# A change to a kernel

A Trainium2 kernel in raw Bass. Each change is traced through the code before it is run; then its result is given, and at the end why.

## The inputs

The reference program's inputs, by name, type and shape:

~~~text
x: float32 [6250, 256]
src: int32 [100000]
dst: int32 [100000]
edge_weight: float32 [100000]
L0_gnn_W_l: float32 [256, 256]
L0_gnn_b_l: float32 [256]
L0_gnn_W_r: float32 [256, 256]
L0_gnn_b_r: float32 [256]
L0_gnn_att: float32 [8, 32]
L0_gnn_bias: float32 [256]
L0_ffn_Wg: float32 [256, 8]
L0_ffn_bg: float32 [8]
L0_ffn_W1: float32 [8, 256, 512]
L0_ffn_b1: float32 [8, 512]
L0_ffn_W2: float32 [8, 512, 256]
L0_ffn_b2: float32 [8, 256]
~~~

## The kernel

This version passes the check below. Parts that the changes do not touch are left out, as marked.

~~~python
from contextlib import ExitStack
import concourse.bass as bass
from concourse import mybir
F32 = mybir.dt.float32
BF16 = mybir.dt.bfloat16
I32 = mybir.dt.int32
U32 = mybir.dt.uint32
ALU = mybir.AluOpType
ACT = mybir.ActivationFunctionType
AX = mybir.AxisListType
P = 128
N, D = 6250, 256
E = 100000
H, C = 8, 32
EXPERTS, HID = 8, 512
KD = D // P
KH = HID // P
SLOPE = 0.2
EPS = 1e-5
NT = 50
NODE_TILES = -(-N // P)
ET = -(-E // P)
# ... lines 23 to 25 left out
BLOCKS = P // H
U = ITEMS // BLOCKS
SCAN = U * P
PAD_DST = NODE_TILES * P - 1
BIG = 1e30
SLOT_TILES = -(-((2 * N + EXPERTS * (P - 1)) // P) // 4) * 4
TINY_WEIGHT = 1e-19
class Chain:
    def __init__(self, eng, sem, base=0):
        self.eng, self.sem, self.base, self.n = eng, sem, base, 0
# ... lines 36 to 44 left out
UN = 4
# ... lines 46 to 51 left out
    def slot(self, ring):
        return self.c % ring
    def turn(self, ring):
        return self.i * (UN // ring) + self.c // ring
def wait(eng, sem, value):
    if not (isinstance(value, int) and value <= 0):
        eng.wait_ge(sem, value)
def pipeline(eng, steps, stages):
    most, least = max(a for a, _ in stages), min(a for a, _ in stages)
    def at(i, c):
        for by, stage in stages:
            g = Step(i, c + by)
            if not isinstance(i, int) or 0 <= g.n < steps:
                stage(g)
    turns = (steps - max(most, 0)) // UN
    for c in range(-most, UN):
        at(0, c)
    with eng.Fori(1, turns) as i:
        for c in range(UN):
            at(i, c)
    for c in range(turns * UN, steps - least):
        at(0, c)
def build(nc, x, src, dst, edge_weight, W_l, b_l, W_r, b_r, att, bias, Wg, bg, W1, b1, W2, b2, out):
    with ExitStack() as whole:
        def keep(name, shape, dt=F32):
            return whole.enter_context(nc.sbuf_tensor(name, shape, dt))
        def dram(name, shape, dt=F32):
            return nc.dram_tensor(name, shape, dt, kind="Internal").ap()
        d = dict(
            src=dram("src_tiles", (ET, P), I32), dst=dram("dst_tiles", (ET, P), I32),
# ... lines 82 to 87 left out
            slots_in=dram("slots_in", (SLOT_TILES * P, D)), slots_out=dram("slots_out", (SLOT_TILES * P, D)),
        )
        s = dict(
            ident=keep("ident", [P, P]), identb=keep("identb", [P, P], BF16),
            iota=keep("iota_row", [P, P]), ones=keep("ones_row", [1, P]),
            X=keep("X", [P, NT, D]),
            slot_of=keep("slot_of", [P, NT, 2], I32), tile_expert=keep("tile_expert", [1, P], I32),
        )
        constants(nc, s)
        with ExitStack() as graph:
            def held(name, shape, dt=F32):
                s[name] = graph.enter_context(nc.sbuf_tensor(name, shape, dt))
            held("jrow", [1, QI * P], I32)
            held("dl", [P, QI * P])
# ... lines 102 to 117 stand in the diff
    with nc.Block() as block:
        @block.gpsimd
        def _(pool):
            nc.gpsimd.memset(s["ident"][:, :], 0.0).then_inc(set_, 1)
            nc.gpsimd.memset(s["identb"][:, :], 0.0).then_inc(set_, 1)
            nc.gpsimd.memset(s["ones"][:, :], 1.0)
            nc.gpsimd.iota(s["iota"][:, :], [[1, P]], base=0, channel_multiplier=0,
                           allow_small_or_imprecise_dtypes=True).then_inc(ramp, 1)
            pool.wait_ge(set_, 2)
            for m in ("ident", "identb"):
# ... lines 128 to 140 stand in the diff
    with ExitStack() as scope:
        def sb(name, shape, dt=F32):
            return scope.enter_context(nc.sbuf_tensor(name, shape, dt))
# ... lines 144 to 150 stand in the diff
        count = sb("count", [1, ET])
        cum = sb("cum", [1, ET])
# ... lines 153 to 167 left out
        ps = scope.enter_context(nc.psum_tensor("ps_spread", [P, 4, 512], F32))
        pt = scope.enter_context(nc.psum_tensor("ps_turn", [P, 2, 512], F32))
        half = ET // 2
# ... lines 171 to 177 stand in the diff
                nc.gpsimd.memset(pad_k[:, :], -2.0).then_inc(pads_set, 1)
                nc.gpsimd.memset(one[:, :], 1.0).then_inc(pads_set, 1)
# ... lines 180 to 182 left out
                pool.wait_ge(padded, 16 * 6)
                for q in range(QI):
                    for i, (rows, table) in enumerate(((rows_d, "dst"), (rows_s, "src"), (rows_w, "weight"))):
# ... lines 186 to 190 left out
            def _(sp):
                flat = {k: d[k].rearrange("t p -> (t p)") for k in ("src", "dst", "weight")}
                for k, a in (("src", src), ("dst", dst), ("weight", edge_weight)):
                    sp.dma_start(flat[k][0:E].rearrange("(a b) -> a b", a=16),
                                 a.rearrange("(a b) -> a b", a=16)).then_inc(padded, 16)
                sp.wait_ge(pads_set, 5)
                for k, pad in (("src", pad_s), ("dst", pad_d), ("weight", pad_w)):
                    sp.dma_start(flat[k][E:EPAD].rearrange("(a b) -> a b", a=1), pad[:, :]).then_inc(padded, 16)
                sp.dma_start(d["key"][0:1, :], pad_k[:, :]).then_inc(stored, 16)
                sp.wait_ge(padded, 16 * 6)
                for i, at in ((0, 0), (1, P - 1)):
                    sp.dma_start(ends[:, i:i + 1, :].rearrange("a i t -> a (i t)"),
                                 d["dst"][:, at:at + 1].rearrange("t o -> o t"),
                                 allow_slow_non_contiguous=True).then_inc(ends_in, 16)
                sp.wait_ge(items_done, 1)
                sp.dma_start(d["node_tile"].rearrange("(q p) o -> p (q o)", p=P), j_idx[:, :],
                             allow_slow_non_contiguous=True).then_inc(stored, 16)
# ... lines 208 to 213 left out
                sp.dma_start(s["jrow"][:, :], d["node_tile"].rearrange("n o -> o n"),
                             allow_slow_non_contiguous=True).then_inc(row_in, 16)
# ... lines 216 to 222 left out
            def _(pe):
                pe.wait_ge(ends_done, 1)
                for a in range(2):
                    for b in range(2):
                        last = nc.tensor.matmul(ps[:, 2 * a + b, 0:half], s["ones"][0:1, :],
                                                offs[0:1, a, b * half:(b + 1) * half], start=True, stop=True)
                last.then_inc(spread, 1)
                for i in range(2 * QI):
                    pe.wait_ge(local_done, 1 if i < QI else 3)
                    if i >= 2:
                        pe.wait_ge(turned_copied, i - 1)
                    from_ = local if i < QI else sf
# ... lines 235 to 251 stand in the diff
                v.wait_ge(ends_in, 32)
                step(nc.vector.tensor_scalar(tile_i[:, :, :], ends[:, :, :], 7, None, ALU.logical_shift_right))
# ... lines 254 to 304 left out
def moments(nc, v, step, stats, mv, std, X, sqrt_ready, sqrt_done):
    for i in range(NT):
        last = nc.vector.bn_stats(stats[:, i, :], X[:, i, :])
    step(last)
    for i in range(NT):
        last = nc.vector.bn_aggr(mv[:, i, :], stats[:, i, :])
    step(last)
# ... lines 312 to 320 stand in the diff
    middle, less_middle, low, residual = sem("p_middle"), sem("p_less_middle"), sem("p_low"), sem("p_residual")
    stored = [sem(f"left_stored{i}") for i in range(4)]
    with ExitStack() as scope:
        def sb(name, shape, dt=F32):
            return scope.enter_context(nc.sbuf_tensor(name, shape, dt))
        X = s["X"]
        W = sb("p_W", [P, KD, 2 * D])
# ... lines 328 to 330 left out
        xT = sb("p_xT", [P, 2, KD * P])
        y = sb("p_y", [P, 4, 2 * D])
# ... lines 333 to 340 stand in the diff
            return s["right"][:, bass.ds(g.n, 1), c, :].rearrange("p a f -> p (a f)")
# ... lines 342 to 348 stand in the diff
                    nc.gpsimd.tensor_tensor(row(g), row(g), bb[:, 2 * D:3 * D], ALU.add).then_inc(residual, 1)
# ... lines 350 to 358 stand in the diff
                    sp.dma_start(bb[:, i * D:(i + 1) * D], b.partition_broadcast(P)).then_inc(w_in, 16)
                def store(g):
                    wait(sp, biased, g.n + 1)
                    sp.dma_start(d["left"][bass.ds(g.n * P, P), :], y[:, g.slot(4), 0:D]).then_inc(stored[g.slot(4)], 16)
                pipeline(sp, NT, [(0, store)])
                for k in range(4):
                    sp.wait_ge(stored[k], 16 * len(range(k, NT, 4)))
            @block.vector
            def _(v):
                step = Chain(v, dve)
                v.wait_ge(x_in, 32)
                moments(nc, v, step, stats, mv, std, X, sqrt_ready, sqrt_done)
                v.wait_ge(w_in, 80)
                def norm(g):
                    wait(v, turned, g.n - 1)
                    nc.vector.tensor_scalar(xn[:, g.slot(2), :], row(g), mv[:, bass.ds(g.n, 1), 0],
                                            std[:, 2, bass.ds(g.n, 1)], ALU.subtract, ALU.mult).then_inc(normed, 1)
                def add_biases(g):
                    wait(v, projected, g.n + 1)
                    wait(v, stored[g.slot(4)], g.turn(4) * 16)
                    wait(v, less_high, g.n - 3)
                    nc.vector.tensor_tensor(y[:, g.slot(4), :], py[:, g.slot(2), :], bb[:, 0:2 * D],
                                            ALU.add).then_inc(biased, 1)
# ... lines 382 to 394 left out
            def _(act):
                act.wait_ge(sqrt_ready, 1)
                nc.scalar.activation(std[:, 1, :], std[:, 0, :], ACT.Sqrt).then_inc(sqrt_done, 1)
                def copy_turned(g):
                    wait(act, turned, g.n + 1)
                    wait(act, projected, g.n - 1)
                    nc.scalar.activation(xT[:, g.slot(2), :], pt[:, g.slot(2), 0:KD * P], ACT.Copy).then_inc(turned_copied, 1)
                def copy_high(g):
                    wait(act, biased, g.n + 1)
# ... lines 404 to 429 left out
G = 4
# ... lines 431 to 435 left out
def scores(nc, d, s, att):
    sem = nc.alloc_semaphore
# ... lines 438 to 443 left out
    turned, turned_copied, scored, kept = sem("g_turned"), sem("g_turned_copied"), sem("g_scored"), sem("g_kept")
    with ExitStack() as scope:
        def sb(name, shape, dt=F32):
            return scope.enter_context(nc.sbuf_tensor(name, shape, dt))
# ... lines 448 to 461 left out
        with nc.Block() as block:
# ... lines 463 to 521 left out
            def _(act):
# ... lines 523 to 527 left out
                def copy_turned(g):
                    wait(act, turned, g.n + 1)
                    wait(act, scored, g.n - 1)
                    nc.scalar.activation(LT[:, g.slot(2), :], p_T[:, :], ACT.Copy).then_inc(turned_copied, 1)
                def keep_scores(g):
                    wait(act, scored, g.n + 1)
                    nc.scalar.activation(s["alpha"][:, bass.ds(g.n * G, G), :],
                                         p_a[:, 0:G * H].rearrange("p (n h) -> p n h", n=G), ACT.Copy).then_inc(kept, 1)
                pipeline(act, GROUPS, [(2, copy_hot), (0, copy_turned), (-1, keep_scores)])
            @block.tensor
            def _(pe):
                pe.wait_ge(att_in, 16 * H)
# ... lines 540 to 545 left out
                regs = [nc.tensor.alloc_register(f"right_tile{n}") for n in range(G)]
# ... lines 547 to 557 left out
                def turn_leaked(g):
                    wait(pe, leaked, g.n + 1)
                    wait(pe, turned_copied, g.n)
# ... lines 561 to 563 left out
                    last.then_inc(turned, 1)
                def score(g):
                    wait(pe, turned_copied, g.n + 1)
                    wait(pe, kept, g.n)
                    for n in range(G):
                        for h in range(KD):
                            at = (n * KD + h) * P
                            last = nc.tensor.matmul(p_a[:, n * H:(n + 1) * H], LT[:, g.slot(2), at:at + P], attm[:, h, :],
                                                    start=(h == 0), stop=(h == KD - 1))
                    last.then_inc(scored, 1)
                pipeline(pe, GROUPS, [(2, turn_hot), (1, spread_rows), (0, turn_leaked), (-1, score)])
BY = 4
def segment_softmax(nc, d, s):
    sem = nc.alloc_semaphore
    inputs_in, ends_in, spreads = sem("m_inputs_in"), sem("m_ends_in"), sem("m_spreads")
    last_spread, last_copied = sem("m_last_spread"), sem("m_last_copied")
# ... lines 580 to 585 stand in the diff
            return scope.enter_context(nc.sbuf_tensor(name, shape, dt))
# ... lines 587 to 592 stand in the diff
        carry = sb("m_carry", [P, 2])
        flat = sb("m_flat", [P, 2, BY * P])
        with nc.sbuf_tensor("m_logs", [BLOCKS, SCAN], F32) as logs, \
                nc.sbuf_tensor("m_breaks", [BLOCKS, SCAN + 1], BF16) as breaks:
# ... lines 597 to 599 left out
        pt = scope.enter_context(nc.psum_tensor("m_pt", [P, 2, BY * P], F32))
        pb = scope.enter_context(nc.psum_tensor("m_pb", [P, 2, BY * P], F32))
        pr = scope.enter_context(nc.psum_tensor("m_pr", [P, 512], F32))
        turns = U // BY
        by_block = s["alpha"][:, :, :].rearrange("p (b u) h -> p u h b", b=BLOCKS)
        def of_turn(tensor, g):
            return tensor[:, bass.ds(g.n * (BY * P), BY * P)]
        with nc.Block() as block:
            @block.sync
            def _(sp):
                sp.dma_start(breaks[:, 0:SCAN], d["breaks"][0:BLOCKS * SCAN, :]
                             .rearrange("(b e) o -> b (e o)", b=BLOCKS)).then_inc(inputs_in, 16)
                sp.dma_start(breaks[:, SCAN:SCAN + 1], d["breaks"][SCAN:SCAN + (BLOCKS - 1) * SCAN + 1, :][::SCAN, :],
                             allow_slow_non_contiguous=True).then_inc(inputs_in, 16)
                sp.dma_start(logs[:, :], d["log_weight"][0:ITEMS, :].rearrange("(b u) e -> b (u e)", b=BLOCKS)
                             ).then_inc(inputs_in, 16)
                for i, at in enumerate((1, SCAN)):
# ... lines 617 to 622 stand in the diff
                for to, from_ in ((to_heads, "ident"), (to_heads_b, "identb")):
                    nc.vector.tensor_copy(to[:, :].rearrange("p (h b) -> p h b", h=H),
                                          s[from_][0:BLOCKS, 0:BLOCKS].unsqueeze(1)
                                          .to_broadcast([BLOCKS, H, BLOCKS])).then_inc(spreads, 1)
                def flatten(g):
                    wait(v, turned, g.n - 1)
                    nc.vector.tensor_copy(flat[:, g.slot(2), :].rearrange("p (u h b) -> p u h b", u=BY, h=H),
                                          by_block[:, bass.ds(g.n * BY, BY), :, :]).then_inc(flattened, 1)
                def copy_breaks(g):
                    wait(v, turned, g.n + 1)
# ... lines 633 to 687 left out
            def _(act):
                def copy_scores(g):
                    wait(act, turned, g.n + 1)
                    nc.scalar.activation(of_turn(A, g), pt[:, g.slot(2), :], ACT.Copy).then_inc(scores_copied, 1)
                pipeline(act, turns, [(0, copy_scores)])
                nc.scalar.preload_act_table_set("natural_log_exp_and_others")
                def exp(g):
                    wait(act, shifted, g.n + 1)
                    nc.scalar.activation(flat[:, g.slot(2), :], flat[:, g.slot(2), :], ACT.Exp).then_inc(expd, 1)
                pipeline(act, turns, [(0, exp)])
            @block.tensor
            def _(pe):
                pe.wait_ge(spreads, 2)
                pe.wait_ge(inputs_in, 48)
                def turn(g):
# ... lines 703 to 710 left out
                    last.then_inc(turned, 1)
# ... lines 712 to 718 left out
                        last = nc.tensor.matmul(pr[0:1, c * P:(c + 1) * P], ends[:, c:c + 1], s["ident"][:, :],
                                                start=True, stop=True)
# ... lines 721 to 723 left out
                def turn_back(g):
                    wait(pe, expd, g.n + 1)
                    wait(pe, back_copied, g.n - 1)
                    for n in range(BY):
                        last = nc.tensor.transpose(pt[:, g.slot(2), n * P:(n + 1) * P],
                                                   flat[:, g.slot(2), n * P:(n + 1) * P], s["ident"][:, :])
                    last.then_inc(back, 1)
                pipeline(pe, turns, [(0, turn_back)])
def aggregate(nc, d, s):
    sem = nc.alloc_semaphore
    loaded = [sem(f"a_loaded{i}") for i in range(RING)]
    cleared, distance, hot = sem("a_cleared"), sem("a_distance"), sem("a_hot")
    weighted_pool, weighted_dve, weights_put = sem("a_weighted_pool"), sem("a_weighted_dve"), sem("a_weights_put")
    summed, added = sem("a_summed"), sem("a_added")
    with ExitStack() as scope:
        def sb(name, shape, dt=F32):
            return scope.enter_context(nc.sbuf_tensor(name, shape, dt))
# ... lines 741 to 743 left out
        W = sb("a_W", [P, 2, G, D + H])
        unit = sb("a_unit", [P, 1])
        acc = s["acc"]
        ps = scope.enter_context(nc.psum_tensor("a_ps", [P, 2, G, 512], F32))
        def weigh_item(eng, g, n, h0, h1):
            return eng.tensor_tensor(
                W[:, g.slot(2), n, h0 * C:h1 * C].rearrange("p (h c) -> p h c", c=C),
                rows[:, g.slot(RING), n, h0 * C:h1 * C].rearrange("p (h c) -> p h c", c=C),
                s["alpha"][:, bass.ds(g.n * G + n, 1), h0:h1].rearrange("p a h -> p (a h)")
                .unsqueeze(2).to_broadcast([P, h1 - h0, C]), ALU.mult)
        with nc.Block() as block:
# ... lines 755 to 767 stand in the diff
                def load(g):
                    r = g.slot(RING)
                    wait(sp, weighted_pool, g.n - (RING - 1))
                    wait(sp, weighted_dve, g.n - (RING - 1))
                    sp.dma_start(rows[:, r, :, :].rearrange("p g f -> p (g f)"),
                                 d["rows"][bass.ds(g.n, 1), :, :].rearrange("a p f -> (a p) f")).then_inc(loaded[r], 16)
                pipeline(sp, GROUPS, [(0, load)])
            @block.scalar
            def _(act):
                act.wait_ge(cleared, 1)
                def distances(g):
                    wait(act, hot, g.n - 1)
                    for n in range(G):
                        last = nc.scalar.activation(far[:, g.slot(2), n, :], s["iota"][:, :], ACT.Abs,
                                                    bias=s["dl"][:, bass.ds(g.n * G + n, 1)], scale=-1.0)
                    last.then_inc(distance, 1)
                def one_hot(g):
                    wait(act, distance, g.n + 1)
                    wait(act, summed, g.n - 1)
                    nc.scalar.activation(hots[:, g.slot(2), :, :], far[:, g.slot(2), :, :], ACT.Relu,
                                         bias=unit[:, 0:1], scale=-1.0).then_inc(hot, 1)
                    nc.scalar.activation(W[:, g.slot(2), :, D:D + H], s["alpha"][:, bass.ds(g.n * G, G), :],
                                         ACT.Copy).then_inc(weights_put, 1)
# ... lines 791 to 797 stand in the diff
                    def stage(g):
                        if n == 0:
                            if g.c % UN == 0:
# ... lines 801 to 812 stand in the diff
                        ins = weigh_item(nc.vector, g, G // 2 + n // 2, h0, h0 + H // 2)
                        if n == G - 1:
                            ins.then_inc(weighted_dve, 1)
# ... lines 816 to 822 stand in the diff
                def sum_(g):
                    wait(pe, weighted_pool, g.n + 1)
# ... lines 825 to 831 stand in the diff
                    last.then_inc(summed, 1)
                pipeline(pe, GROUPS, [(0, sum_)])
def route(nc, s, Wg, bg):
    sem = nc.alloc_semaphore
    gate_in, dve, inverted, divided, added = sem("r_gate_in"), sem("dve_route"), sem("r_inverted"), sem("r_divided"), sem("r_added")
    sqrt_ready, sqrt_done, listed = sem("r_sqrt_ready"), sem("r_sqrt_done"), sem("r_listed")
    normed, turned, turned_copied, gated = sem("r_normed"), sem("r_turned"), sem("r_turned_copied"), sem("r_gated")
    consts, masked, counted = sem("r_consts"), sem("r_masked"), sem("r_counted")
    with ExitStack() as scope:
        def sb(name, shape, dt=F32):
            return scope.enter_context(nc.sbuf_tensor(name, shape, dt))
        X, acc = s["X"], s["acc"]
# ... lines 844 to 847 left out
        xT = sb("r_xT", [P, 2, KD * P])
        staged = sb("r_staged", [P, 2, D])
        before, every = sb("r_before", [P, P]), sb("r_every", [P, P])
# ... lines 851 to 854 left out
        best, which = sb("r_best", [P, NT]), sb("r_which", [P, NT])
# ... lines 856 to 861 left out
        slot = sb("r_slot", [P, NT, EXPERTS])
# ... lines 863 to 869 left out
        with nc.Block() as block:
            @block.gpsimd
            def _(pool):
# ... lines 873 to 889 left out
            def _(sp):
                sp.dma_start(wg[:, :, :], Wg.rearrange("(k p) e -> p k e", p=P)).then_inc(gate_in, 16)
                sp.dma_start(bgb[:, :], bg.partition_broadcast(P)).then_inc(gate_in, 16)
# ... lines 893 to 901 left out
                def add(g):
                    wait(v, divided, g.n + 1)
                    nc.vector.tensor_tensor(row(g), row(g), sums(g), ALU.add).then_inc(added, 1)
# ... lines 905 to 954 left out
                step(nc.vector.tensor_copy(s["tile_expert"][:, :], expert_f[:, :]))
            @block.scalar
            def _(act):
                act.wait_ge(sqrt_ready, 1)
                nc.scalar.activation(std[:, 1, :], std[:, 0, :], ACT.Sqrt).then_inc(sqrt_done, 1)
                def copy_turned(g):
                    wait(act, turned, g.n + 1)
                    wait(act, gated, g.n - 1)
                    nc.scalar.activation(xT[:, g.slot(2), :], pt[:, g.slot(2), 0:KD * P], ACT.Copy).then_inc(turned_copied, 1)
                def stage(g):
                    wait(act, normed, g.n + 1)
                    wait(act, turned, g.n - 1)
                    nc.scalar.activation(staged[:, g.slot(2), :], acc[:, bass.ds(g.n, 1), 0:D]
                                         .rearrange("p a f -> p (a f)"), ACT.Copy).then_inc(listed, 1)
                pipeline(act, NT, [(1, stage), (0, copy_turned)])
            @block.tensor
            def _(pe):
                pe.wait_ge(gate_in, 32)
                def turn(g):
                    wait(pe, listed, g.n + 1)
                    wait(pe, turned_copied, g.n - 1)
# ... lines 976 to 978 left out
                    last.then_inc(turned, 1)
                def gate(g):
                    wait(pe, turned_copied, g.n + 1)
                    for h in range(KD):
                        last = nc.tensor.matmul(pg[:, bass.ds(g.n, 1), :].rearrange("p a e -> p (a e)"),
                                                xT[:, g.slot(2), h * P:(h + 1) * P], wg[:, h, :],
                                                start=(h == 0), stop=(h == KD - 1))
                    last.then_inc(gated, 1)
                pipeline(pe, NT, [(1, turn), (0, gate)])
                pe.wait_ge(consts, 6)
                pe.wait_ge(masked, 1)
                for a, m in enumerate((before, every)):
# ... lines 991 to 998 stand in the diff
    rest = N - last_tile * P
    with nc.sbuf_tensor("s_word", [P, 1], F32) as word, nc.sbuf_tensor("s_rows", [P, 4, D], F32) as rows, nc.sbuf_tensor("s_idx", [P, 4, 2], I32) as idx, \
            nc.Block() as block:
        @block.gpsimd
        def _(pool):
# ... lines 1004 to 1015 left out
            send(Step(0, last_tile), rest)
# ... lines 1017 to 1019 left out
        def _(v):
            def copy(g):
                r = g.slot(4)
                wait(v, sent[r], g.turn(4) * 32)
                nc.vector.tensor_copy(rows[:, r, :], s["acc"][:, bass.ds(g.n, 1), 0:D]
                                      .rearrange("p a f -> p (a f)")).then_inc(copied, 1)
# ... lines 1026 to 1066 stand in the diff
                    sp.dma_start(x[:, r, :], d["slots_in"][bass.ds(g.n * P, P), :]).then_inc(loaded[r], 16)
                def store(g):
                    r = g.slot(4)
                    wait(sp, done, g.n + 1)
                    sp.dma_start(d["slots_out"][bass.ds(g.n * P, P), :], y[:, r, :]).then_inc(stored[r], 16)
# ... lines 1072 to 1115 stand in the diff
                    for k in range(KD):
                        last = nc.tensor.transpose(pt[:, g.slot(2), k * P:(k + 1) * P],
# ... lines 1118 to 1149 stand in the diff
    fetched = [sem(f"c_fetched{i}") for i in range(4)]
    stored = sem("c_stored")
    last_tile = NODE_TILES - 1
    rest = N - last_tile * P
    with nc.sbuf_tensor("c_rows", [P, 4, 2, D], F32) as rows, nc.sbuf_tensor("c_idx", [P, 4, 2], I32) as idx, \
            nc.sbuf_tensor("c_sum", [P, 2, D], F32) as both, nc.Block() as block:
        @block.gpsimd
        def _(pool):
            def fetch(g):
                r = g.slot(4)
                wait(pool, fetched[r], g.turn(4) * 32)
# ... lines 1161 to 1173 left out
        def _(v):
            def add(g):
                r = g.slot(4)
                xi = s["X"][:, bass.ds(g.n, 1), :].rearrange("p a f -> p (a f)")
                wait(v, fetched[r], (g.turn(4) + 1) * 32)
                wait(v, added, g.n - 1)
                nc.vector.tensor_tensor(both[:, g.slot(2), :], rows[:, r, 0, :], rows[:, r, 1, :], ALU.add).then_inc(first, 1)
                wait(v, first, g.n + 1)
                nc.vector.tensor_tensor(xi, xi, both[:, g.slot(2), :], ALU.add).then_inc(added, 1)
            pipeline(v, NODE_TILES, [(0, add)])
        @block.sync
        def _(sp):
            by = 8
            for t in range(0, last_tile, by):
                sp.wait_ge(added, t + by)
                sp.dma_start(out[t * P:(t + by) * P, :].rearrange("(t p) f -> p t f", p=P),
                             s["X"][:, t:t + by, :]).then_inc(stored, 16)
            sp.wait_ge(added, NODE_TILES)
            sp.dma_start(out[last_tile * P:N, :], s["X"][0:rest, last_tile, :]).then_inc(stored, 16)
            sp.wait_ge(stored, 16 * (last_tile // by + 1))
# ... lines 1194 to 1208 left out
~~~

## The check

Each version is built for the chip and then run in the instruction-level simulator with its race detector on. The run must end, and the outputs must be finite and agree with the reference within bounds. A version can fail by a data race, a semaphore race, a deadlock, NaN or inf, wrong values, a read of memory that it has not written, or a refusal by the build. The simulator fills memory that was never written with NaN and refuses most reads of bytes that still belong to an earlier tile. The race detector takes semaphore waits and drains, with what follows from them, as order. Queue order serves between TensorE's matmuls and transposes, except in the row-tile case below; on another engine it does not order a compute instruction's write after an earlier compute instruction's read, whatever the distance. It also counts as data races, when nothing orders them, two engines on one PSUM bank and 32-partition quadrant, reads included; two matmuls from different row tiles of one tiling mode into one bank and quadrant; and two Pool instructions in which different Q7 cores both read or both write the same 16 partitions, the cores being counted from each operand's start partition. A wait on an engine's compute instruction covers its earlier compute instructions. Most reads of SBUF or PSUM bytes last written under another tensor's name are refused, padding included.

## Change 1, to the kernel above

~~~diff
--- before.py
+++ after.py
@@ -102,16 +102,19 @@
             held("alpha", [P, ITEMS, H])
             with ExitStack() as scope:
                 s["srcs"] = scope.enter_context(nc.sbuf_tensor("item_src", [P, QI * P], I32))
-                schedule(nc, d, s, src, dst, edge_weight)
+                schedule(nc, d, s, x, src, dst, edge_weight)
                 s["right"] = scope.enter_context(nc.sbuf_tensor("right_rows", [P, NT, 3, D], BF16))
-                project(nc, d, s, x, W_l, b_l, W_r, b_r, bias)
+                project(nc, d, s, W_l, b_l, W_r, b_r, bias)
                 scores(nc, d, s, att)
             segment_softmax(nc, d, s)
             held("acc", [P, NT, D + H])
             aggregate(nc, d, s)
             route(nc, s, Wg, bg)
-            spread_tokens(nc, d, s)
-        experts(nc, d, s, W1, b1, W2, b2)
+            with nc.sbuf_tensor("w1", [P, EXPERTS, KD, HID], F32) as s["w1"], \
+                    nc.sbuf_tensor("w2", [P, EXPERTS, KH, D], F32) as s["w2"], \
+                    nc.sbuf_tensor("b1_column", [P, EXPERTS, KH], F32) as s["b1"]:
+                spread_tokens(nc, d, s, W1, b1, W2)
+        experts(nc, d, s, b2)
         combine(nc, d, s, out)
 def constants(nc, s):
     set_, ramp = nc.alloc_semaphore("const_set"), nc.alloc_semaphore("const_ramp")
@@ -128,13 +131,13 @@
                 nc.gpsimd.affine_select(out=s[m][:, :], in_=s[m][:, :], compare_op=ALU.not_equal, fill=1.0,
                                         base=0, pattern=[[-1, P]], channel_multiplier=1).then_inc(ramp, 1)
             pool.wait_ge(ramp, 3)
-def schedule(nc, d, s, src, dst, edge_weight):
+def schedule(nc, d, s, x, src, dst, edge_weight):
     sem = nc.alloc_semaphore
     pads_set, padded, ends_in, ends_done = sem("pads_set"), sem("padded"), sem("ends_in"), sem("ends_done")
     spread, spread_copied, items_done = sem("spread"), sem("spread_copied"), sem("items_done")
     gathered = [sem(f"gathered{i}") for i in range(3)]
     local_done, turned, turned_copied = sem("local_done"), sem("turned"), sem("turned_copied")
-    zero_set, zeroed = sem("zero_set"), sem("zeroed")
+    cleared, s["x_in"] = sem("x_cleared"), sem("x_in")
     keys_back, floored, logged = sem("keys_back"), sem("weights_floored"), sem("weights_logged")
     weights_done, breaks_done = sem("weights_done"), sem("breaks_done")
     stored, row_in, dve, numbered = sem("stored"), sem("row_in"), sem("dve_schedule"), sem("numbered")
@@ -144,7 +147,6 @@
         npad = EPAD - E
         pad_d, pad_s, pad_w = sb("pad_d", [1, npad], I32), sb("pad_s", [1, npad], I32), sb("pad_w", [1, npad])
         pad_k = sb("pad_k", [1, 1])
-        zero = sb("zero", [P, 4 * D])
         ends = sb("ends", [1, 2, ET], I32)
         tile_i = sb("tile_i", [1, 2, ET], I32)
         tile_f = sb("tile_f", [1, 2, ET])
@@ -171,7 +173,7 @@
         with nc.Block() as block:
             @block.gpsimd
             def _(pool):
-                nc.gpsimd.memset(zero[:, :], 0.0).then_inc(zero_set, 1)
+                nc.gpsimd.memset(s["X"][:, N // P:NT, :], 0.0).then_inc(cleared, 1)
                 nc.gpsimd.memset(pad_d[:, :], PAD_DST).then_inc(pads_set, 1)
                 nc.gpsimd.memset(pad_s[:, :], 0).then_inc(pads_set, 1)
                 nc.gpsimd.memset(pad_w[:, :], 1.0).then_inc(pads_set, 1)
@@ -235,17 +237,17 @@
                     nc.tensor.transpose(pt[:, i % 2, 0:P], from_[:, i % QI, :], s["ident"][:, :]).then_inc(turned, 1)
             @block.scalar
             def _(act):
-                act.wait_ge(zero_set, 1)
-                for t in range(0, SLOT_TILES, 4):
-                    act.dma_start(d["slots_in"][t * P:(t + 4) * P, :].rearrange("(p a) f -> p (a f)", a=4),
-                                  zero[:, :]).then_inc(zeroed, 16)
+                full = N // P
+                act.wait_ge(padded, 16 * 3)
+                act.dma_start(s["X"][:, 0:full, :], x[0:full * P, :].rearrange("(t p) f -> p t f", p=P)).then_inc(s["x_in"], 16)
+                act.wait_ge(cleared, 1)
+                act.dma_start(s["X"][0:N - full * P, full, :], x[full * P:N, :]).then_inc(s["x_in"], 16)
                 for i in range(2 * QI):
                     act.wait_ge(turned, i + 1)
                     to = (s["dl"] if i < QI else s["srcs"])[:, (i % QI) * P:(i % QI + 1) * P]
                     nc.scalar.activation(to, pt[:, i % 2, 0:P], ACT.Copy).then_inc(turned_copied, 1)
                 act.wait_ge(floored, 1)
                 nc.scalar.activation(rows_w[:, :, :], rows_w[:, :, :], ACT.Ln).then_inc(logged, 1)
-                act.wait_ge(zeroed, 16 * (SLOT_TILES // 4))
             @block.vector
             def _(v):
                 step = Chain(v, dve)
@@ -312,9 +314,9 @@
     nc.vector.tensor_scalar(std[:, 0, :], mv[:, :, 1], EPS, None, ALU.add).then_inc(sqrt_ready, 1)
     v.wait_ge(sqrt_done, 1)
     step(nc.vector.reciprocal(std[:, 2, :], std[:, 1, :]))
-def project(nc, d, s, x, W_l, b_l, W_r, b_r, bias):
+def project(nc, d, s, W_l, b_l, W_r, b_r, bias):
     sem = nc.alloc_semaphore
-    x_in, w_in, cleared = sem("x_in"), sem("w_in"), sem("x_cleared")
+    x_in, w_in = s["x_in"], sem("w_in")
     sqrt_ready, sqrt_done, dve = sem("p_sqrt_ready"), sem("p_sqrt_done"), sem("dve_project")
     normed, turned, turned_copied = sem("p_normed"), sem("p_turned"), sem("p_turned_copied")
     projected, biased, high, less_high = sem("p_projected"), sem("p_biased"), sem("p_high"), sem("p_less_high")
@@ -333,8 +335,6 @@
         r1, r2 = sb("p_r1", [P, 2, D]), sb("p_r2", [P, 2, D])
         pt = scope.enter_context(nc.psum_tensor("p_pt", [P, 2, 512], F32))
         py = scope.enter_context(nc.psum_tensor("p_py", [P, 2, 512], F32))
-        full = N // P
-        rest = N - full * P
         def row(g):
             return X[:, bass.ds(g.n, 1), :].rearrange("p a f -> p (a f)")
         def part(g, c):
@@ -342,7 +342,6 @@
         with nc.Block() as block:
             @block.gpsimd
             def _(pool):
-                nc.gpsimd.memset(X[:, full:NT, :], 0.0).then_inc(cleared, 1)
                 pool.wait_ge(w_in, 80)
                 def add_bias(g):
                     wait(pool, normed, g.n + 1)
@@ -350,9 +349,6 @@
                 pipeline(pool, NT, [(0, add_bias)])
             @block.sync
             def _(sp):
-                sp.dma_start(X[:, 0:full, :], x[0:full * P, :].rearrange("(t p) f -> p t f", p=P)).then_inc(x_in, 16)
-                sp.wait_ge(cleared, 1)
-                sp.dma_start(X[0:rest, full, :], x[full * P:N, :]).then_inc(x_in, 16)
                 for i, w in enumerate((W_l, W_r)):
                     sp.dma_start(W[:, :, i * D:(i + 1) * D], w.rearrange("(k p) f -> p k f", p=P)).then_inc(w_in, 16)
                 for i, b in enumerate((b_l, b_r, bias)):
@@ -580,6 +576,7 @@
     flattened, turned, scores_copied = sem("m_flattened"), sem("m_turned"), sem("m_scores_copied")
     breaks_copied, dve = sem("m_breaks_copied"), sem("dve_softmax")
     to_row, row, to_col, col = sem("m_to_row"), sem("m_row"), sem("m_to_col"), sem("m_col")
+    zero_set, zeroed = sem("zero_set"), sem("zeroed")
     shifted, expd, back, back_copied = sem("m_shifted"), sem("m_expd"), sem("m_back"), sem("m_back_copied")
     with ExitStack() as scope:
         def sb(name, shape, dt=F32):
@@ -587,6 +584,7 @@
         A = sb("m_A", [P, SCAN])
         R = sb("m_R", [P, SCAN + 1])
         to_heads, to_heads_b = sb("m_to_heads", [BLOCKS, P]), sb("m_to_heads_b", [BLOCKS, P], BF16)
+        zero = sb("m_zero", [P, 4 * D])
         ends = sb("m_ends", [P, 2])
         end_keys = sb("m_end_keys", [1, 2, BLOCKS])
         rows = sb("m_rows", [1, 8, P])
@@ -617,6 +615,14 @@
                     sp.dma_start(end_keys[:, i:i + 1, :].rearrange("a i b -> a (i b)"),
                                  d["key"][at:at + (BLOCKS - 1) * SCAN + 1, :][::SCAN, :].rearrange("b o -> o b"),
                                  allow_slow_non_contiguous=True).then_inc(ends_in, 16)
+                sp.wait_ge(zero_set, 1)
+                for t in range(0, SLOT_TILES, 4):
+                    sp.dma_start(d["slots_in"][t * P:(t + 4) * P, :].rearrange("(p a) f -> p (a f)", a=4),
+                                 zero[:, :]).then_inc(zeroed, 16)
+                sp.wait_ge(zeroed, 16 * (SLOT_TILES // 4))
+            @block.gpsimd
+            def _(pool):
+                nc.gpsimd.memset(zero[:, :], 0.0).then_inc(zero_set, 1)
             @block.vector
             def _(v):
                 step = Chain(v, dve)
@@ -755,13 +761,12 @@
             @block.gpsimd
             def _(pool):
                 nc.gpsimd.memset(unit[:, :], 1.0).then_inc(cleared, 1)
-                nc.gpsimd.memset(acc[:, :, :], 0.0).then_inc(cleared, 1)
                 def weigh(g):
                     wait(pool, summed, g.n - 1)
                     wait(pool, loaded[g.slot(RING)], (g.turn(RING) + 1) * 16)
                     for n in range(G // 2):
-                        last = weigh_item(nc.gpsimd, g, n, 0, H)
-                    last.then_inc(weighted_pool, 1)
+                        weigh_item(nc.gpsimd, g, n, 0, H)
+                    weigh_item(nc.gpsimd, g, G // 2, 0, H // 2).then_inc(weighted_pool, 1)
                 pipeline(pool, GROUPS, [(0, weigh)])
             @block.sync
             def _(sp):
@@ -791,7 +796,7 @@
                 pipeline(act, GROUPS, [(1, distances), (0, one_hot)])
             @block.vector
             def _(v):
-                v.wait_ge(cleared, 2)
+                nc.vector.memset(acc[:, :, :], 0.0).then_inc(added, 1)
                 regs = [nc.vector.alloc_register(f"acc_tile{n}") for n in range(UN * G)]
                 tiles = []
                 def add(n):
@@ -801,12 +806,12 @@
                                 tiles[:] = node_tiles(nc.vector, regs, s, g)
                             wait(v, summed, g.n + 1)
                         to = acc[:, bass.ds(tiles[g.c % UN * G + n], 1), :].rearrange("p a f -> p (a f)")
-                        wait(v, added, g.n * G + n)
+                        wait(v, added, g.n * G + n + 1)
                         nc.vector.tensor_tensor(to, to, ps[:, g.slot(2), n, 0:D + H], ALU.add).then_inc(added, 1)
                     return stage
                 def weigh(n):
                     def stage(g):
-                        if n == 0:
+                        if n == 1:
                             wait(v, summed, g.n - 1)
                             wait(v, loaded[g.slot(RING)], (g.turn(RING) + 1) * 16)
                         h0 = n % 2 * (H // 2)
@@ -816,7 +821,7 @@
                     return stage
                 stages = []
                 for n in range(G):
-                    stages += [(0, add(n)), (2, weigh(n))]
+                    stages += [(0, add(n))] + [(2, weigh(n))] * (n > 0)
                 pipeline(v, GROUPS, stages)
             @block.tensor
             def _(pe):
@@ -825,7 +830,7 @@
                     wait(pe, weighted_dve, g.n + 1)
                     wait(pe, weights_put, g.n + 1)
                     wait(pe, hot, g.n + 1)
-                    wait(pe, added, (g.n - 1) * G)
+                    wait(pe, added, (g.n - 1) * G + 1)
                     for n in range(G):
                         last = nc.tensor.matmul(ps[:, g.slot(2), n, 0:D + H], hots[:, g.slot(2), n, :],
                                                 W[:, g.slot(2), n, :], start=True, stop=True)
@@ -991,8 +996,9 @@
                     last = nc.tensor.matmul(pc[:, a, 0:TE], m[:, :], both[:, :, :].rearrange("p t e -> p (t e)"),
                                             start=True, stop=True)
                 last.then_inc(counted, 1)
-def spread_tokens(nc, d, s):
+def spread_tokens(nc, d, s, W1, b1, W2):
     sem = nc.alloc_semaphore
+    w_in = s["w_in"] = sem("w_in_experts")
     copied, indexed, first = sem("s_copied"), sem("s_indexed"), sem("s_first")
     sent = [sem(f"s_sent{i}") for i in range(4)]
     last_tile = NODE_TILES - 1
@@ -1026,41 +1032,47 @@
                 nc.vector.tensor_copy(idx[:, r, :], s["slot_of"][:, bass.ds(g.n, 1), :]
                                       .rearrange("p a k -> p (a k)")).then_inc(copied, 1)
             pipeline(v, NODE_TILES, [(0, copy)])
-def experts(nc, d, s, W1, b1, W2, b2):
+        @block.sync
+        def _(sp):
+            for e in range(EXPERTS):
+                sp.dma_start(s["b1"][:, e, :], b1[e, :].rearrange("(m p) -> p m", p=P),
+                             allow_slow_non_contiguous=True).then_inc(w_in, 16)
+                sp.dma_start(s["w1"][:, e, :, :], W1[e, :, :].rearrange("(k p) f -> p k f", p=P)).then_inc(w_in, 16)
+                sp.dma_start(s["w2"][:, e, :, :], W2[e, :, :].rearrange("(k p) f -> p k f", p=P)).then_inc(w_in, 16)
+def experts(nc, d, s, b2):
     sem = nc.alloc_semaphore
-    w_in = sem("e_w_in")
+    w_in, w_goal, b2_in = s["w_in"], 16 * 3 * EXPERTS, sem("e_b2_in")
     loaded = [sem(f"e_loaded{i}") for i in range(4)]
     stored = [sem(f"e_stored{i}") for i in range(4)]
-    turned, turned_copied, up, biased = sem("e_turned"), sem("e_turned_copied"), sem("e_up"), sem("e_biased")
-    gelued, back, back_copied, down, done = sem("e_gelued"), sem("e_back"), sem("e_back_copied"), sem("e_down"), sem("e_done")
+    turned, turned_copied, placed, up = sem("e_turned"), sem("e_turned_copied"), sem("e_placed"), sem("e_up")
+    gelued, down, done = sem("e_gelued"), sem("e_down"), sem("e_done")
     with ExitStack() as scope:
         def sb(name, shape, dt=F32):
             return scope.enter_context(nc.sbuf_tensor(name, shape, dt))
-        w1, w2 = sb("e_w1", [P, EXPERTS, KD, HID]), sb("e_w2", [P, EXPERTS, KH, D])
-        b1b, b2b = sb("e_b1", [P, EXPERTS, HID]), sb("e_b2", [P, EXPERTS, D])
+        w1, w2, b1 = s["w1"], s["w2"], s["b1"]
+        b2b = sb("e_b2", [P, EXPERTS, D])
         x = sb("e_x", [P, 4, D])
         xT = sb("e_xT", [P, 2, D])
-        h = sb("e_h", [P, 2, HID])
-        hg = sb("e_hg", [P, 2, HID])
+        w1_own = sb("e_w1_own", [P, 2, KD, HID])
         hT = sb("e_hT", [P, 2, HID])
         y = sb("e_y", [P, 4, D])
         pt = scope.enter_context(nc.psum_tensor("e_pt", [P, 2, 512], F32))
         ph = scope.enter_context(nc.psum_tensor("e_ph", [P, 2, 512], F32))
-        pT = scope.enter_context(nc.psum_tensor("e_pT", [P, 2, 512], F32))
         py = scope.enter_context(nc.psum_tensor("e_py", [P, 2, 512], F32))
-        def expert(eng, reg, g):
-            eng.load(reg, s["tile_expert"][0:1, bass.ds(g.n, 1)])
-            return eng.snap(reg, min_val=0, max_val=EXPERTS - 1)
+        def expert_reader(eng, name):
+            regs = [eng.alloc_register(f"{name}{c}") for c in range(UN)]
+            held = []
+            def expert(g):
+                if g.c % UN == 0:
+                    eng.load(regs, s["tile_expert"][0:1, bass.ds(g.n, UN)])
+                    held[:] = [eng.snap(r, min_val=0, max_val=EXPERTS - 1) for r in regs]
+                return held[g.c % UN]
+            return expert
         with nc.Block() as block:
             @block.sync
             def _(sp):
-                for e in range(EXPERTS):
-                    sp.dma_start(w1[:, e, :, :], W1[e, :, :].rearrange("(k p) f -> p k f", p=P)).then_inc(w_in, 16)
-                    sp.dma_start(w2[:, e, :, :], W2[e, :, :].rearrange("(k p) f -> p k f", p=P)).then_inc(w_in, 16)
-                sp.dma_start(b1b[:, :, :], b1.rearrange("e f -> (e f)").partition_broadcast(P)
-                             .rearrange("p (e f) -> p e f", e=EXPERTS)).then_inc(w_in, 16)
                 sp.dma_start(b2b[:, :, :], b2.rearrange("e f -> (e f)").partition_broadcast(P)
-                             .rearrange("p (e f) -> p e f", e=EXPERTS)).then_inc(w_in, 16)
+                             .rearrange("p (e f) -> p e f", e=EXPERTS)).then_inc(b2_in, 16)
                 def load(g):
                     r = g.slot(4)
                     wait(sp, turned, g.n - 3)
@@ -1072,44 +1084,50 @@
                 pipeline(sp, SLOT_TILES, [(4, load), (-1, store)])
                 for r in range(4):
                     sp.wait_ge(stored[r], 16 * (SLOT_TILES // 4))
+            @block.gpsimd
+            def _(pool):
+                expert = expert_reader(nc.gpsimd, "w1_expert")
+                pool.wait_ge(w_in, w_goal)
+                def place(g):
+                    e = expert(g)
+                    wait(pool, up, g.n - 1)
+                    nc.gpsimd.tensor_copy(w1_own[:, g.slot(2), :, :],
+                                          w1[:, bass.ds(e, 1), :, :].rearrange("p a k f -> p (a k) f")
+                                          ).then_inc(placed, 1)
+                pipeline(pool, SLOT_TILES, [(0, place)])
             @block.vector
             def _(v):
-                v.wait_ge(w_in, 16 * (2 * EXPERTS + 2))
-                reg1, reg2 = nc.vector.alloc_register("b1_expert"), nc.vector.alloc_register("b2_expert")
+                expert = expert_reader(nc.vector, "b2_expert")
+                v.wait_ge(b2_in, 16)
                 def copy_turned(g):
                     wait(v, turned, g.n + 1)
                     wait(v, up, g.n - 1)
                     nc.vector.tensor_copy(xT[:, g.slot(2), :], pt[:, g.slot(2), 0:D]).then_inc(turned_copied, 1)
-                def add_b1(g):
-                    e = expert(nc.vector, reg1, g)
-                    wait(v, up, g.n + 1)
-                    wait(v, gelued, g.n - 1)
-                    nc.vector.tensor_tensor(h[:, g.slot(2), :], ph[:, g.slot(2), :],
-                                            b1b[:, bass.ds(e, 1), :].rearrange("p a f -> p (a f)"),
-                                            ALU.add).then_inc(biased, 1)
-                def copy_back(g):
-                    wait(v, back, g.n + 1)
-                    wait(v, down, g.n - 1)
-                    nc.vector.tensor_copy(hT[:, g.slot(2), :], pT[:, g.slot(2), :]).then_inc(back_copied, 1)
                 def add_b2(g):
                     r = g.slot(4)
-                    e = expert(nc.vector, reg2, g)
+                    e = expert(g)
                     wait(v, down, g.n + 1)
                     wait(v, stored[r], g.turn(4) * 16)
                     nc.vector.tensor_tensor(y[:, r, :], py[:, g.slot(2), 0:D],
                                             b2b[:, bass.ds(e, 1), :].rearrange("p a f -> p (a f)"),
                                             ALU.add).then_inc(done, 1)
-                pipeline(v, SLOT_TILES, [(2, copy_turned), (1, add_b1), (0, copy_back), (-1, add_b2)])
+                pipeline(v, SLOT_TILES, [(2, copy_turned), (0, add_b2)])
             @block.scalar
             def _(act):
+                expert = expert_reader(nc.scalar, "b1_expert")
+                act.wait_ge(w_in, w_goal)
                 def gelu(g):
-                    wait(act, biased, g.n + 1)
-                    wait(act, back, g.n - 1)
-                    nc.scalar.activation(hg[:, g.slot(2), :], h[:, g.slot(2), :], ACT.Gelu).then_inc(gelued, 1)
+                    e = expert(g)
+                    wait(act, up, g.n + 1)
+                    wait(act, down, g.n - 1)
+                    for m in range(KH):
+                        last = nc.scalar.activation(hT[:, g.slot(2), m * P:(m + 1) * P], ph[:, g.slot(2), m * P:(m + 1) * P],
+                                                    ACT.Gelu, bias=b1[:, bass.ds(e, 1), m])
+                    last.then_inc(gelued, 1)
                 pipeline(act, SLOT_TILES, [(0, gelu)])
             @block.tensor
             def _(pe):
-                reg1, reg2 = nc.tensor.alloc_register("w1_expert"), nc.tensor.alloc_register("w2_expert")
+                expert = expert_reader(nc.tensor, "w2_expert")
                 def turn(g):
                     wait(pe, loaded[g.slot(4)], (g.turn(4) + 1) * 16)
                     wait(pe, turned_copied, g.n - 1)
@@ -1118,32 +1136,27 @@
                                                    x[:, g.slot(4), k * P:(k + 1) * P], s["ident"][:, :])
                     last.then_inc(turned, 1)
                 def layer1(g):
-                    e = expert(nc.tensor, reg1, g)
                     wait(pe, turned_copied, g.n + 1)
-                    wait(pe, biased, g.n - 1)
-                    for k in range(KD):
-                        last = nc.tensor.matmul(ph[:, g.slot(2), :], xT[:, g.slot(2), k * P:(k + 1) * P],
-                                                w1[:, bass.ds(e, 1), k, :].rearrange("p a f -> p (a f)"),
-                                                start=(k == 0), stop=(k == KD - 1))
+                    wait(pe, placed, g.n + 1)
+                    wait(pe, gelued, g.n - 1)
+                    for m in range(KH):
+                        for k in range(KD):
+                            last = nc.tensor.matmul(ph[:, g.slot(2), m * P:(m + 1) * P],
+                                                    w1_own[:, g.slot(2), k, m * P:(m + 1) * P],
+                                                    xT[:, g.slot(2), k * P:(k + 1) * P],
+                                                    start=(k == 0), stop=(k == KD - 1))
                     last.then_inc(up, 1)
-                def turn_back(g):
+                def layer2(g):
+                    e = expert(g)
                     wait(pe, gelued, g.n + 1)
-                    wait(pe, back_copied, g.n - 1)
-                    for m in range(KH):
-                        last = nc.tensor.transpose(pT[:, g.slot(2), m * P:(m + 1) * P],
-                                                   hg[:, g.slot(2), m * P:(m + 1) * P], s["ident"][:, :])
-                    last.then_inc(back, 1)
-                def layer2(g):
-                    e = expert(nc.tensor, reg2, g)
-                    wait(pe, back_copied, g.n + 1)
                     wait(pe, done, g.n - 1)
                     for m in range(KH):
                         last = nc.tensor.matmul(py[:, g.slot(2), 0:D], hT[:, g.slot(2), m * P:(m + 1) * P],
                                                 w2[:, bass.ds(e, 1), m, :].rearrange("p a f -> p (a f)"),
                                                 start=(m == 0), stop=(m == KH - 1))
                     last.then_inc(down, 1)
-                pe.wait_ge(w_in, 16 * (2 * EXPERTS + 2))
-                pipeline(pe, SLOT_TILES, [(2, turn), (1, layer1), (0, turn_back), (-1, layer2)])
+                pe.wait_ge(w_in, w_goal)
+                pipeline(pe, SLOT_TILES, [(2, turn), (1, layer1), (0, layer2)])
 def combine(nc, d, s, out):
     sem = nc.alloc_semaphore
     listed, first, added = sem("c_listed"), sem("c_first"), sem("c_added")
~~~

### Trace

1. Diff, in order.
 - `build`: `x` goes to `schedule`; `w1`, `w2`, `b1` become SBUF tensors around `spread_tokens`; `experts` runs after they close.
 - `schedule`: `zero` goes; Pool clears `X[:, 48:50]` (`x_cleared`); ACT waits on `padded`, then loads `X` (`s["x_in"]`). `project` loses these loads and the memset.
 - `segment_softmax`: gains `m_zero`, a Pool memset and the `slots_in` clearing on SP.
 - `aggregate`: the `acc` memset moves to DVE (`added` + 1); half of item 2 moves to Pool.
 - `spread_tokens`: SP loads the expert weights (`w_in_experts`).
 - `experts`: layer 1 is computed transposed; Pool copies `w1_own`; GELU takes `b1` as bias; `pT` and its stages go.

2. Space in `spread_tokens`, the tightest place. `ITEMS` and `QI` are left out. E=100000 gives ET=782 and NODE_TILES=49; items of at least 830, in a multiple of 64, suggest 832, with QI·P=896.
 - Kept: 512+256+512+512+51200+400+512 = 53904.
 - Graph: 3584+3584+26624+52800 = 86592.
 - Weights: 32768+32768+128 = 65664.
 - Local: 4+4096+32 = 4132.
 - Sum 210292, against 224−16, about 208 KiB or about 212,800 bytes. It fits if those constants are as inferred. The softmax total includes unseen tensors and cannot be formed.

3. Does anything overwrite `w1` after its scope closes? By stack placement it starts near 53904+86592 = 140496. `experts` allocates 8192+4096+2048+8192+4096+4096 = 30720 bytes from about 53904, ending near 84624. There is no overlap, and the reads are under the names that wrote the bytes. The readers Pool, ACT and PE wait for `w_goal` = 16·3·8 = 384, which is the total of all 24 loads.

4. `schedule`, X load. 6250//128 = 48, with 106 rows over. Pool's memset covers tiles 48 and 49; ACT waits `cleared` ≥ 1 before `X[0:106, 48]`. `project` waits for `x_in` ≥ 32, the total of two DMAs. The data accesses are ordered.

5. `act.wait_ge(padded, 16 * 3)`: which increments can meet 48? SP issues three DMAs of edge data, each `then_inc(padded, 16)`. It then does `sp.wait_ge(pads_set, 5)`, which concerns Pool memsets only, and issues three more DMAs, each also `then_inc(padded, 16)`. No line between the triples waits for `padded`; the first SP wait on it is `padded, 16 * 6`, after all six.

6. Could the issue order on SP close that? The Trainium skill's page on DMA states that completion is not FIFO per issuing engine. It also states that a wait for a count of one DMA can pass on increments from a later DMA sharing the semaphore. With 400000-byte loads first and three short pad rows after them, 48 can be reached from two loads plus one pad, or from partial counts of several. So the wait at 48 has no fixed set of increments behind it. The pad increments are not ordered with ACT's wait either.

7. Does it matter that no data depends on this wait? It only delays the X load, and `X` has its own semaphores, so values survive. The check, however, names a wait that different increments can meet as a failure in itself. The older 96 wait needs all six and is definite. `project` gives its SP stores four semaphores, `stored[g.slot(4)]`, so each intermediate wait has one possible set. The new wait has no such separation.

8. `segment_softmax`: Pool's memset increments `zero_set`, SP waits 1, then issues 108/4 = 27 stores and waits `zeroed` ≥ 432, the total. `slots_in` is complete before the scatter.

9. `aggregate`. Pool writes items 0, 1 and heads 0–3 of item 2. DVE n=1 gives item 2, h0=4; n=2 gives item 3, h0=0; n=3 gives item 3, h0=4: complete and disjoint. The removed n=0 stage carried the `summed` and `loaded` waits, and `if n == 1` carries them now. `added` starts at 1 from the memset; add (0,0) waits 1, add (1,0) waits 5. PE at g=2 waits 1·4+1 = 5, the four adds of group 0. ACT's `cleared` ≥ 1 now has only the unit memset behind it.

10. `experts`, shapes. `ph[:, slot, m*P:...]` is `w1_own` chunk transposed times `xT`: hidden units on partitions, tokens on columns. `b1` loaded as `(m p) -> p m` gives a [P,1] bias at `[:, e, m]`. `hT` is then the stationary operand of layer 2 with `w2[:, e, m, :]`, as before. In one `ph` bank the four groups run one after another, each closed before the next start clears bits, and nothing is added to an earlier group.

11. `experts`, waits. At g=0, 50 and 107, layer 1 needs `placed` g+1 and `gelued` g−1 (slot reuse at distance 2); GELU waits `up` g+1 and `down` g−1; Pool waits `up` g−1. PE's order turn(g+2), layer1(g+1), layer2(g) needs copy(g), gelu(g−1) and add_b2(g−2), all of which are reachable, so no cycle appears. Readers load at g.c%4 = 0: PE and DVE run 26 loop turns with a tail from c=104, and the last read is entries 104–107 of 128.

12. Weighing. The expert rewrite, the space and the aggregate counts hold on the printed lines. The fault expected first is in `schedule`: ACT's intermediate wait on `padded`, which six unordered DMA increments share. Forecast: a semaphore race is reported there, before any later phase matters. The doubt left is whether the detector treats DMAs of one queue as finishing in order.

Verdict before the run: it fails with a semaphore race (chance of passing: 20 in 100).

### Result

The version failed with a semaphore race.

~~~text
SemaphoreRace: Activation (I-227) waits for semaphore $103 padded >= 48, which can be met by SP (I-153) (incremented it to 16), SP (I-154) (incremented it to 32), SP (I-155) (incremented it to 48) and also by SP (I-157) (incremented it to 64), SP (I-158) (incremented it to 80), SP (I-159) (incremented it to 96): on hardware the wait may pass after either.
~~~

## Trying a fix

Step 5 already found this fault. The waiter I-227 is ACT's `act.wait_ge(padded, 16 * 3)` on $103. SP's I-153 to I-155 are the three edge loads (16, 32, 48); I-157 to I-159 are the three pad stores (64, 80, 96), to be issued only after 48.

~~~diff
--- before.py
+++ after.py
@@ -197,4 +197,5 @@
                                  a.rearrange("(a b) -> a b", a=16)).then_inc(padded, 16)
                 sp.wait_ge(pads_set, 5)
+                sp.wait_ge(padded, 16 * 3)
                 for k, pad in (("src", pad_s), ("dst", pad_d), ("weight", pad_w)):
                     sp.dma_start(flat[k][E:EPAD].rearrange("(a b) -> a b", a=1), pad[:, :]).then_inc(padded, 16)
~~~

SP now waits for 48 before it issues any pad store, so those three increments follow the three that ACT's wait counts, and 48 has one meaning. The waits for 96 keep their total. SP waits only on its own earlier loads, so no cycle arises and no space is added. The remaining risk is a fault hidden so far, in the partly unprinted softmax space or in the rewritten expert phase. Chance of passing: 82 in 100.

The patched version passed the check.

The run confirms that the added `sp.wait_ge(padded, 16 * 3)` removes the reported race; the patched version was not run on a chip. It cures the ambiguity: at 48 only the three edge-data DMAs can have counted. It gives up the overlap of the pad stores with those DMAs. A semaphore of its own for the pad stores, with the waits for 96 split to match, would keep that overlap.

## Why change 1 failed

The rule is the message's: a wait must not be one that a different set of increments can meet. The Trainium skill's page on DMA agrees, since completion is not FIFO per issuing engine and an early wait can pass on a later DMA's share. An increment outside the count is safe when it is ordered after the wait, or after the increments that the wait counted.

Before the change every printed wait on `padded` was for the total of all the DMAs, which only the full set meets.

On a chip the early pass would corrupt nothing, by the code: ACT's next line copies `x` into `s["X"]`, and neither is touched by the edge or pad DMAs. Only the checker objects here. That chip behaviour is not run.

The trace in hindsight. Steps 5 and 6 decided it, and they hold.

Step 11 is incomplete where PE "needs copy(g), gelu(g−1) and add_b2(g−2)": these are only the slot-reuse waits. Layer 1 of g+1 also waits `turned_copied` and `placed` at g+2, so copy(g+1) and place(g+1); layer 2 of g waits `gelued` at g+1, so gelu(g). These are still reachable, so no cycle appears. Its "26 loop turns" is off by one: `turns` is 26, but the first turn is unrolled before `eng.Fori(1, turns)` and the tail starts at c=104, so the loop itself runs 25.

Step 2 guessed `ITEMS` and `QI`, whose lines are left out, and called `spread_tokens` the tightest place without the other phases' totals; step 3 assumed stack placement.

The result settles step 12's doubt for this wait: the detector does not take the increments of these six SP DMAs on `padded` as landing in order, although they share one queue. The patched version's pass settles the space and `experts` doubts for the build and the simulator only.

To carry over. When a change adds a wait on a semaphore that several DMAs in flight increment, check whether its value is the total of all of them; an intermediate value needs the later DMAs ordered after that wait or after the increments that it counts, or a semaphore of their own.
